# A change to a kernel

A Trainium2 kernel in raw Bass. Each change is traced through the code before it is run; then its result is given, and at the end why.

## The inputs

From the reference program:

~~~python
kernel_name = 'mk_prb_d1_jaxref_r2_9d93a5'
~~~

The reference program's inputs, by name, type and shape:

~~~text
L0_attn_x: float32 [2, 4096, 512]
L0_attn_A_ssm: float32 [512, 16]
L0_attn_B_ssm: float32 [512, 16]
L0_attn_C_ssm: float32 [512, 16]
L0_attn_D_ssm: float32 [512]
L0_attn_scale1: float32 [512]
L0_attn_scale2: float32 [512]
L0_attn_w1: float32 [512, 2048]
L0_attn_b1: float32 [2048]
L0_attn_w2: float32 [2048, 512]
L0_attn_b2: float32 [512]
L0_ffn_w_gate: float32 [1408, 512]
L0_ffn_w_up: float32 [1408, 512]
L0_ffn_w_down: float32 [512, 1408]
~~~

## The kernel

This version passes the check below. Parts that the changes do not touch are left out, as marked.

~~~python
from contextlib import ExitStack
import concourse.bass as bass
from concourse import mybir
ALU = mybir.AluOpType
ACT = mybir.ActivationFunctionType
F32 = mybir.dt.float32
F32R = mybir.dt.float32r
I32 = mybir.dt.int32
AX = mybir.AxisListType.X
P = 128
TOK = 8192
NT = TOK // P
D = 512
KD = D // P
FI = 1408
FF = 2048
NST = 16
# ... lines 18 to 32 stand in the diff
        + [("w", 27), ("w", 28), ("h", 1), ("w", 29), ("x", 1)] + [("w", i) for i in range(30, 34)])
NJ = len(HEAD)
JOBS = list(HEAD)
for _s in range(3, NSTEP + 1):
    JOBS.append(("h", _s - 1))
    if _s % 3 == 0 and _s // 3 < NT - 1:
        JOBS.append(("x", _s // 3 + 1))
JOF = {job: m for m, job in enumerate(JOBS)}
LASTJ = len(JOBS) - 1
# ... lines 42 to 50 left out
def turns(s):
    h = h_jobs(s - 1)[0]
    x = h_jobs(s - 2)[1]
    return [m for m in (h, x) if m is not None]
TURNS = list(range(NJ)) + [m for s in range(NSTEP + 2) for m in turns(s)]
TPOS = {m: n + 1 for n, m in enumerate(TURNS)}
# ... lines 57 to 63 left out
LOADS = [p for p in PLAN if p]
LOADAT = {p: n for n, p in enumerate(LOADS)}
LATER = PLAN[8:]
def plan_slice(s):
    def upto(s):
        return min(len(LATER), (len(LATER) * (s + 1) + S0 - 4) // (S0 - 3))
    return range(upto(s - 1) if s else 0, max(upto(s), upto(s - 1) if s else 0))
def job_width(m):
    kind, i = JOBS[m]
    if kind == "x" or (kind == "w" and i < 22):
        return 512
    return CW[(i - 22) // 4] if kind == "w" else CW[i % 3]
def build(nc, x, A, B, C, Dv, sc1, sc2, w1, b1, w2, b2, wg, wu, wd, cst, out):
# ... lines 77 to 83 stand in the diff
    r_V = nc.dram_tensor("r_V", [P, D * NST], F32, kind="Internal").ap()
    r_s = nc.dram_tensor("r_s", [3, D * NST], F32, kind="Internal").ap()
    with ExitStack() as ctx:
        def sbt(c, name, shape, dt=F32):
            return c.enter_context(nc.sbuf_tensor(name, shape, dt))
        def sem(name):
            return ctx.enter_context(nc.semaphore(name))
# ... lines 91 to 104 stand in the diff
        Wu = [sbt(actx, f"Wu{h}", [P, KD, FI], F32R) for h in range(2)]
        xin = sbt(actx, "xin", [P, 4, 512])
        src = sbt(actx, "src", [P, 2, 512])
        qa = sbt(actx, "qa", [P, 3, 512])
        qb = sbt(actx, "qb", [P, 2, 512])
        qs = sbt(actx, "qs", [P, 4, 2, 32])
        XT = [sbt(actx, f"XT{h}", [P, 2, KD, P], F32R) for h in range(2)]
        HT = [sbt(actx, f"HT{h}", [P, 2, 4, P], F32R) for h in range(2)]
        sg = sbt(actx, "sg", [P, 512])
        st6 = sbt(actx, "st6", [P, 2, 6])
# ... lines 115 to 120 stand in the diff
        kE = sbt(kctx, "kE", [P, 4, P + 1])
        kC = sbt(kctx, "kC", [P, 4, P])
        kW = sbt(kctx, "kW", [P, NST, P])
        kR = sbt(kctx, "kR", [P, 256])
        kvb = sbt(kctx, "kvb", [P, 4, 256])
        kve = sbt(kctx, "kve", [P, 4, 256])
        kctx.close()
        ub = sbt(pctx, "ub", [P, 32, 8, 16])
# ... lines 129 to 142 stand in the diff
        Wp = {}
        def piece(f):
            Wp[f] = [sbt(mctx, f"Wp{f}_{h}", [P, 2, D], F32R) for h in range(2)]
        for f in range(9, 14):
            piece(f)
        xl1 = sbt(mctx, "xl1", [P, D])
        yl1 = sbt(mctx, "yl1", [P, D])
# ... lines 150 to 168 left out
        zx, xl, yl = [zx0, zx1], [xl0, xl1], [yl0, yl1]
        PB, ACC = [bank[7], bank[4]], bank[0:4]
        mctx.close()
        s_mx, s_sc, s_rc, s_rw, s_pa, s_ab = sem("mx"), sem("sc"), sem("rc"), sem("rw"), sem("pa"), sem("ab")
        s_t, s_q, s_ph, s_tr, s_hi, s_lo, s_src = (
            sem("t"), sem("q"), sem("ph"), sem("tr"), sem("hi"), sem("lo"), sem("src"))
        s_g, s_gu, s_sg, s_dn, s_z = sem("g"), sem("gu"), sem("sg"), sem("dn"), sem("z")
# ... lines 176 to 192 stand in the diff
            return 0 if t < 4 else t % 2
        def before(t):
            return t - 1 if 1 <= t <= 4 else t - 2 if t >= 6 else None
        def w_dst(i):
            if i < 22:
                W = (Wg, Wu)[i % 2]
# ... lines 199 to 206 left out
        def job_dst(m):
            kind, i = JOBS[m]
# ... lines 209 to 226 left out
        def sync_program(e):
            def load_w(m):
                if m >= NJ or HEAD[m][0] == "h":
                    return
                kind, i = HEAD[m]
# ... lines 232 to 235 left out
            def px_load(n):
                if n >= len(LOADS):
                    return
                if n >= 4:
                    kind, t = LOADS[n - 4]
# ... lines 241 to 251 left out
            def kernel_w_out(j):
                if j % 8 == 7:
# ... lines 254 to 256 left out
                    e.dma_start(r_W[g * P:(g + 1) * P, o * P:(o + 8) * P],
                                kW[:, o:o + 8].rearrange("p n k -> p (n k)")).then_inc(d_rW[i % 2], 16)
            def kernel_row(g):
                e.wait_ge(s_kR, g + 1)
                e.dma_start(r_K[g * P:(g + 1) * P], kR[:]).then_inc(d_rK, 16)
            def u_out(t):
                if t % 8 == 7:
                    b = t // 8
# ... lines 265 to 290 stand in the diff
                else:
                    e.wait_ge(s_pa, (36, 37, 34, 35)[i] + 1)
                e.dma_start(xin[:, i % 4], xt[i]).then_inc(d_xs[i % 4], 16)
            def z_out(i):
# ... lines 295 to 306 stand in the diff
                e.wait_ge(s_hi, LASTJ + 1)
                e.wait_ge(s_lo, LASTJ + 1)
                e.wait_ge(s_ph, LASTJ + 1)
                for i in range(4):
                    e.wait_ge(d_zo[i], 16 * (NT // 4))
            def vectors():
                ssm_done()
                e.dma_start(b2r[:], bass.AP(b2.tensor, 0, [[0, P], [1, D]])).then_inc(d_cv[0], 16)
                e.dma_start(vec[:, 16:20], sc2.rearrange("(k p) -> p k", p=P), allow_slow_non_contiguous=True
# ... lines 316 to 335 left out
            def pre_load(t):
# ... lines 337 to 339 left out
                if t == 5:
                    e.wait_ge(s_dn, NSTEP)
                    e.wait_ge(s_gu, NSTEP)
                if p is not None:
                    e.wait_ge(s_hs, p + 1)
# ... lines 345 to 352 stand in the diff
                    e.wait_ge(s_zx0, t)
                e.dma_start(zl[:], r_Z[t]).then_inc(d_zl, 16)
            def prepare(t, part):
                if t >= NT:
                    return
                if part == 0 and t + 1 < NT:
                    z_load(t + 1)
                if part == 2:
                    if t < 4:
                        pre_load(t + 1)
                    elif t < NT - 2:
                        pre_load(t + 2)
            def window(s):
                i, k = s // 3, s - S0
                if s >= 5 and s % 3 == 2 and s <= NSTEP:
                    z_out(i - 1)
                for n in plan_slice(s):
                    if LATER[n]:
# ... lines 371 to 399 stand in the diff
                px_load(n)
            for m in range(NJ + 2):
# ... lines 402 to 410 left out
                if 4 <= m < 36:
                    h = m - 4
                    e.wait_ge(s_kVm, h + 1)
                    e.dma_start(r_V[:, h * 256:(h + 1) * 256], kve[:, h % 4]).then_inc(d_rV[h % 4], 16)
                if 0 <= j < 64:
                    kernel_w_out(j + 1)
                if m == 1:
# ... lines 418 to 426 stand in the diff
                if m == NJ - 1:
# ... lines 428 to 430 left out
            for s in range(NSTEP + 1):
                window(s)
                if s == PRE0 - 1:
# ... lines 434 to 456 left out
            for i in range(8):
# ... lines 458 to 473 stand in the diff
            def gu_half(s, bi, part=range(KD)):
                i, c = s // 3, s % 3
                n, o = CW[c], CO[c]
                W, bk = ((Wg, GB[s % 2]), (Wu, UB_[s % 2]))[bi]
                for k in part:
                    for p_, (xh, wh) in enumerate(PASSES):
                        if bi == 0 and k == 0 and p_ == 0:
                            e.wait_ge(s_lo, max(TPOS[JOF["x", i]], TPOS[WLAST]))
                            if s >= 2:
                                e.wait_ge(s_src, NSOURCE[JOF["h", s - 2]])
                        ins = e.matmul(bk[:, 0:n], XT[xh][:, i % 2, k, :], W[wh][:, k, o:o + n],
                                       start=(k == 0 and p_ == 0), stop=(k == KD - 1 and p_ == 2))
                        if k == KD - 1 and p_ == 2:
                            ins.then_inc((s_g, s_gu)[bi], 1)
            def down(s):
                i, c = s // 3, s % 3
                nk = CW[c] // P
                m = JOF["h", s]
                for k in range(nk):
                    for p_, (hh, wh) in enumerate(PASSES):
# ... lines 494 to 499 left out
                        ins = e.matmul(DNB[:], HT[hh][:, s % 2, k, :], Wd[wh][:, 4 * c + k, :],
                                       start=(c == 0 and k == 0 and p_ == 0),
                                       stop=(c == 2 and k == nk - 1 and p_ == 2))
                        if k == nk - 1 and p_ == 2:
                            ins.then_inc(s_dn, 1)
            def kernel_sum(j):
                g, n = j // NST, j % NST
                e.wait_ge(s_kC, j + 1)
                if g >= 2 and n == 0:
# ... lines 509 to 556 stand in the diff
                    e.wait_ge(s_z, NT)
                    e.wait_ge(s_lo, LASTJ + 1)
                else:
                    e.wait_ge(s_hlo, t - 1)
                for k in range(KD):
                    ins = e.matmul(T[:, k * P:(k + 1) * P], X[:, k * P:(k + 1) * P], ident,
                                   is_transpose=True, start=True, stop=True)
                ins.then_inc(s_hs, 1)
            def mlp1(n):
# ... lines 566 to 570 left out
                    e.wait_ge(s_gl, n - 1)
# ... lines 572 to 578 stand in the diff
                                       start=(k == 0 and p_ == 0), stop=(k == KD - 1 and p_ == 2))
                ins.then_inc(s_w1, 1)
            def mlp2(n):
# ... lines 582 to 585 left out
                if n == 0:
                    e.wait_ge(s_src, NSOURCE[JOF["h", NSTEP - 1]])
                for j in range(4):
                    if f == 0 and b:
                        e.wait_ge(s_o, 4 * (b - 1) + j + 1)
                    for p_, (gh, wh) in enumerate(PASSES):
                        ins = e.matmul(ACC[j][:], G2[gh][:, n % 2, j * P:(j + 1) * P], Wp[f][wh][:, 1, :],
# ... lines 593 to 625 left out
        def vector_program(e):
            n_rs = [0, 0]
            def rsqrt(which, s_step, v, y, t, s_end=None):
# ... lines 629 to 645 left out
                def best():
                    after()
                    ins = e.scalar_tensor_tensor(y, t, 1.5, y, ALU.add, ALU.mult)
# ... lines 649 to 666 left out
            def front(m, between=None):
                kind, i = JOBS[m]
# ... lines 669 to 684 left out
                if kind == "w":
                    e.wait_ge(s_rc, m + 1)
                    e.tensor_scalar(r_, r_, SHRINK, None, ALU.mult).then_inc(s_rw, 1)
            def mid_a(m):
                n = job_width(m)
                Aa, Bb = qa[:, m % 3, 0:n], qb[:, m % 2, 0:n]
                e.wait_ge(s_ab, m + 1)
                e.scalar_tensor_tensor(Aa, Bb, FLOOR, Aa, ALU.max, ALU.add).then_inc(s_t, 1)
            def mid_b(m):
                n = job_width(m)
                Aa, Bb = qa[:, m % 3, 0:n], qb[:, m % 2, 0:n]
                e.wait_ge(s_t, m + 1)
                e.scalar_tensor_tensor(Bb, Bb, FLOOR, Aa, ALU.max, ALU.subtract).then_inc(s_q, 1)
# ... lines 698 to 704 stand in the diff
                n = LOADAT["bn", t]
                e.wait_ge(d_px[n % 4], 16 * (n // 4 + 1))
# ... lines 707 to 711 left out
            def batch_rsqrt(b):
                v = rtmp[:, 0].rearrange("p (a c) -> p a c", a=2)
# ... lines 714 to 741 left out
            def kernel_heads():
# ... lines 743 to 753 left out
                e.reciprocal(ks[:, OM], ks[:, OM]).then_inc(s_kd, 1)
                e.wait_ge(s_kd, 5)
                e.scalar_tensor_tensor(ks[:, OM], ks[:, TH], 2.0, ks[:, OM], ALU.mult, ALU.mult).then_inc(s_kd, 1)
                e.wait_ge(s_kd, 6)
                e.wait_ge(d_kin[1], 16)
                e.tensor_tensor(ks[:, CF], ks[:, OM], kA[:, 1], ALU.mult).then_inc(s_kd, 1)
                e.wait_ge(s_kd, 7)
                e.wait_ge(d_kin[4], 16)
                e.tensor_tensor(ks[:, CF], ks[:, CF], kv[:, 1].unsqueeze(2).to_broadcast([P, 4, NST]), ALU.mult
                                ).then_inc(s_kd, 1)
                e.wait_ge(s_kd, 8)
                e.wait_ge(d_kin[2], 16)
                e.tensor_tensor(ks[:, CC], ks[:, CF], kA[:, 2], ALU.mult).then_inc(s_kd, 1)
# ... lines 767 to 782 stand in the diff
                e.wait_ge(d_xs[i % 4], 16 * (i // 4 + 1))
                e.tensor_tensor(xin[:, i % 4], DNB[:], xin[:, i % 4], ALU.add).then_inc(s_z, 1)
            todo = []
            def window(s):
                i, c = s // 3, s % 3
# ... lines 788 to 810 stand in the diff
                for n in plan_slice(s):
                    if not LATER[n]:
                        continue
                    kind, t = LATER[n]
                    if kind == "bn":
# ... lines 816 to 818 left out
                    if kind == "bn" and t % 8 == 7:
                        todo.extend(batch_rsqrt(t // 8))
                    if kind == "uw" or t == 15:
# ... lines 822 to 829 stand in the diff
                    hi, lo = Wp[f][0][:, r], Wp[f][1][:, r]
                    e.wait_ge(s_whi, n + 1)
                    e.tensor_tensor(lo, wst[:, n % 2], hi.bitcast(F32), ALU.subtract).then_inc(s_wlo, 1)
            def tile_add(t):
                X, Y = xl[slot(t)][:], yl[slot(t)][:]
                e.wait_ge(d_xl[t % 2], 16 * (t // 2 + 1))
# ... lines 836 to 842 stand in the diff
                ss, vv, yy, tt = (rs2[:, t % 2, i:i + 1] for i in range(4))
                e.wait_ge(s_sq, t + 1)
                e.tensor_scalar(vv, ss, 1.0 / D, 1e-6, ALU.mult, ALU.add).then_inc(s_r2, 1)
# ... lines 846 to 850 left out
                e.tensor_scalar(X, X, yy, None, ALU.mult).then_inc(s_hs0, 1)
            def tile_low(t):
                b, j = t // 4, t % 4
                T = bank[7] if t < 4 else [bank[5], bank[6]][t % 2]
                H = [hT[h][b % 2] for h in range(2)]
                e.wait_ge(s_hhi, t + 1)
                for k in range(KD):
                    ins = e.scalar_tensor_tensor(
# ... lines 859 to 882 left out
            for m in range(NJ + 2):
                if m < NJ:
                    kind, i = HEAD[m]
# ... lines 886 to 928 left out
        def scalar_program(e):
            def magnitude(m):
# ... lines 931 to 934 left out
                e.activation(qb[:, m % 2, 0:n], qa[:, m % 3, 0:n], ACT.Abs, scale=BIG).then_inc(s_ab, 1)
            def high(m):
# ... lines 937 to 943 stand in the diff
                if kind == "h" and i >= 2:
                    e.wait_ge(s_dn, i - 1)
                e.activation(hi, tin, ACT.Copy).then_inc(s_hi, 1)
            def silu(s):
# ... lines 948 to 951 left out
                e.activation(sg[:, 0:n], GB[s % 2][:, 0:n], ACT.Silu).then_inc(s_sg, 1)
            def kernel_heads():
                e.wait_ge(d_kin[0], 16)
                e.activation(ks[:, E0], kA[:, 0], ACT.Exp).then_inc(s_ka, 1)
                e.wait_ge(s_kd, 1)
                e.activation(ks[:, TH], ks[:, LAM], ACT.Tanh, scale=0.5).then_inc(s_ka, 1)
                e.activation(ks[:, A8], ks[:, LAM], ACT.Exp, scale=-128.0).then_inc(s_ka, 1)
            def kernel_taps(j):
# ... lines 960 to 970 stand in the diff
                    e.wait_ge(s_kd, 9)
                if j >= 4:
                    e.wait_ge(s_kK, j - 3)
                e.activation(kC[:, j % 4], kE[:, j % 4, 1:P + 1], ACT.Copy, scale=ks[:, CC, g, n:n + 1]
                             ).then_inc(s_kC, 1)
            def kernel_row(g):
                e.wait_ge(s_kK, g * NST + 16)
# ... lines 978 to 981 left out
                e.activation(kR[:, 0:P - 1], KB[g % 2][:, 0:P - 1], ACT.Copy).then_inc(s_kRa, 1)
                e.wait_ge(s_kRa, g + 1)
                e.activation(kR[:, P - 1:P], KB[g % 2][:, P - 1:P], ACT.Identity, bias=kv[:, 0, g:g + 1]
                             ).then_inc(s_kR, 1)
# ... lines 986 to 1008 stand in the diff
                if s == 2:
# ... lines 1010 to 1028 stand in the diff
                    e.wait_ge(d_wl[n % 2], 16 * (n // 2 + 1))
                    e.activation(Wp[f][0][:, r], wst[:, n % 2], ACT.Copy).then_inc(s_whi, 1)
            def tile_square(t):
# ... lines 1032 to 1034 left out
                e.activation(yl[slot(t)][:], xl[slot(t)][:], ACT.Square, accum_out=rs2[:, t % 2, 0:1]
                             ).then_inc(s_sq, 1)
            def tile_high(t):
                b, j = t // 4, t % 4
                T = bank[7] if t < 4 else [bank[5], bank[6]][t % 2]
                H = hT[0][b % 2]
# ... lines 1041 to 1050 left out
                for k in range(KD):
                    ins = e.activation(H[:, k, j * P:(j + 1) * P], T[:, k * P:(k + 1) * P], ACT.Copy,
                                       scale=vec[:, 16 + k:17 + k])
# ... lines 1054 to 1108 left out
        def gpsimd_program(e):
            def scaled(m):
                kind, i = JOBS[m]
# ... lines 1112 to 1118 left out
                e.tensor_tensor(blk(qa[:, m % 3, 0:n]), blk(job_src(m)), bc(qs[:, m % 4, 1, 0:n // 16], n // 16),
                                ALU.mult).then_inc(s_pa, 1)
            def dequant(m):
                n = job_width(m)
                e.wait_ge(s_q, m + 1)
                e.tensor_tensor(blk(qa[:, m % 3, 0:n]), blk(qb[:, m % 2, 0:n]), bc(qs[:, m % 4, 0, 0:n // 16], n // 16),
                                ALU.mult).then_inc(s_ph, 1)
            def kernel_w(j):
                if j % 2:
                    g, n = j // NST, j % NST
                    e.wait_ge(s_kE, j + 1)
                    if j == 1:
                        e.wait_ge(d_kin[2], 16)
# ... lines 1132 to 1152 stand in the diff
                h, x_ = h_jobs(s)
# ... lines 1154 to 1170 stand in the diff
                e.wait_ge(d_zl, 16 * (t + 1))
# ... lines 1172 to 1175 left out
                elif t == 4:
                    e.wait_ge(s_lo, LASTJ + 1)
                    e.wait_ge(s_z, NT)
                    for i in range(4):
                        e.wait_ge(d_zo[i], 16 * (NT // 4))
                e.tensor_tensor(zz, zl[:], b2r[:], ALU.add).then_inc(s_zx0, 1)
# ... lines 1182 to 1228 left out
def constants():
    import math
    import numpy as np
    c = np.zeros((P, C_N), np.float32)
    c[:, C_ID:C_ID + P] = np.eye(P, dtype=np.float32)
# ... lines 1234 to 1241 stand in the diff
    import concourse.bacc as _bacc
# ... lines 1243 to 1255 left out
~~~

## The check

Each version is built for the chip and then run in the instruction-level simulator with its race detector on. The run must end, and the outputs must be finite and agree with the reference within bounds. A version can fail by a data race, a semaphore race, a deadlock, NaN or inf, wrong values, a read of memory that it has not written, or a refusal by the build. The simulator fills memory that was never written with NaN and refuses most reads of bytes that still belong to an earlier tile.

## Change 1, to the kernel above

~~~diff
--- before.py
+++ after.py
@@ -18,15 +18,15 @@
 CW = [512, 512, 384]
 CO = [0, 512, 1024]
 NSTEP = 3 * NT
-NU = 64
+NV = 32
 NB = NT // 4
-S0 = 50
-PRE0 = S0 + 2 * NU + 2
+S0 = 112
+PRE0 = 180
 BIG = 4194304.0
 FLOOR = 1.5 * BIG
 SHRINK = 1.0 - 1.5 * 2.0 ** -22
 MAGIC = float(0x5F3759DF)
-C_ID, C_IOTA, C_DT, C_J, C_MASK, C_N = 0, 128, 257, 273, 274, 290
+C_ID, C_DT, C_J, C_MASK, C_IOTA, C_N = 0, 128, 144, 145, 149, 278
 E0, LAM, TH, OM, CF, CC, A8, NL = range(8)
 PASSES = ((0, 0), (0, 1), (1, 0))
 HEAD = ([("w", i) for i in range(22)] + [("x", 0)] + [("w", i) for i in range(22, 27)] + [("h", 0)]
@@ -77,7 +77,7 @@
     xt = x.rearrange("b (c t) d -> (b c) t d", t=P)
     ot = out.rearrange("b (c t) d -> (b c) t d", t=P)
     r_U = nc.dram_tensor("r_U", [32, P, NT, 16], F32, kind="Internal").ap()
-    r_Y = nc.dram_tensor("r_Y", [32, P, NT, 16], F32, kind="Internal").ap()
+    r_Y = nc.dram_tensor("r_Y", [16, P, P * 16], F32, kind="Internal").ap()
     r_Z = nc.dram_tensor("r_Z", [NT, P, D], F32, kind="Internal").ap()
     r_K = nc.dram_tensor("r_K", [D, 256], F32, kind="Internal").ap()
     r_W = nc.dram_tensor("r_W", [D, NST * P], F32, kind="Internal").ap()
@@ -91,14 +91,14 @@
         def sems(name, n):
             return [sem(f"{name}{i}") for i in range(n)]
         bank = [ctx.enter_context(nc.psum_tensor(f"bank{i}", [P, 512], F32)) for i in range(8)]
-        GB, UB_, TRB, DNB, SSB = [bank[0], bank[2]], [bank[1], bank[3]], [bank[4], bank[5]], bank[6], bank[7]
+        GB, UB_, TRB, DNB, SSB = [bank[0], bank[2]], [bank[1], bank[3]], bank[5], bank[6], [bank[4], bank[7]]
         KB = [bank[6], bank[7]]
-        cs = sbt(ctx, "cs", [P, C_N])
+        cs = sbt(ctx, "cs", [P, C_IOTA])
         ident = cs[:, C_ID:C_ID + P]
         mv = sbt(ctx, "mv", [P, NT, 2])
         rst = sbt(ctx, "rst", [P, 8, 2, 8])
-        rtmp = sbt(ctx, "rtmp", [P, 3, 16])
-        a128 = sbt(ctx, "a128", [P, NU])
+        rtmp = sbt(ctx, "rtmp", [P, 2, 16])
+        a128 = sbt(ctx, "a128", [P, 2 * NV])
         actx = ExitStack()
         Wd = [sbt(actx, f"Wd{h}", [P, 11, D], F32R) for h in range(2)]
         Wg = [sbt(actx, f"Wg{h}", [P, KD, FI], F32R) for h in range(2)]
@@ -115,6 +115,7 @@
         pctx = ExitStack()
         px = sbt(pctx, "px", [P, 4, D])
         kctx = ExitStack()
+        kI = sbt(kctx, "kI", [P, P + 1])
         kA = sbt(kctx, "kA", [P, 3, 4, NST])
         kv = sbt(kctx, "kv", [P, 2, 4])
         ks = sbt(kctx, "ks", [P, 8, 4, NST])
@@ -129,14 +130,14 @@
         pctx.close()
         sctx = ExitStack()
         base_ssm = nc.sbuf_base
-        sT = sbt(sctx, "sT", [P, 2, 8, P])
-        sV = sbt(sctx, "sV", [P, 2, P])
-        sW = sbt(sctx, "sW", [P, 2, P])
         sU = sbt(sctx, "sU", [P, NT, 16])
-        sUc = sbt(sctx, "sUc", [P, 16, NT])
-        sY = sbt(sctx, "sY", [P, NT, 16])
-        sS = sbt(sctx, "sS", [P, 16, 32])
-        sB = sbt(sctx, "sB", [P, 16, 32])
+        sUc = sbt(sctx, "sUc", [P, 2, 16, NT])
+        sT = sbt(sctx, "sT", [P, 2, 2, 4, P])
+        sV = sbt(sctx, "sV", [P, 2, 4, 2, NST])
+        sW = sbt(sctx, "sW", [P, 2, 2, P])
+        sY = sbt(sctx, "sY", [P, P, 16])
+        sS = sbt(sctx, "sS", [P, 4, 32])
+        sB = sbt(sctx, "sB", [P, 2, 4, 32])
         sctx.close()
         actx.close()
         mctx = ExitStack()
@@ -176,17 +177,17 @@
         s_bn, s_ba, s_rs, s_rb, s_uw = sem("bn"), sem("ba"), sem("rs"), sem("rb"), sem("uw")
         s_kd, s_ka, s_kE, s_kC, s_kK = sem("kd"), sem("ka"), sem("kE"), sem("kC"), sem("kK")
         s_kRa, s_kR, s_kWn, s_kVe, s_kVm = sem("kRa"), sem("kR"), sem("kWn"), sem("kVe"), sem("kVm")
-        s_uc, s_sT, s_e, s_scan, s_sb, s_y, s_yo, s_sBz = (
-            sem("uc"), sem("sT"), sem("e"), sem("scan"), sem("sb"), sem("y"), sem("yo"), sem("sBz"))
+        s_uc, s_e, s_scan, s_sb, s_y, s_yo, s_sz = (
+            sem("uc"), sem("e"), sem("scan"), sem("sb"), sem("y"), sem("yo"), sem("sz"))
         s_whi, s_wlo, s_xn, s_x1, s_sq, s_r2, s_hs0 = (
             sem("whi"), sem("wlo"), sem("xn"), sem("x1"), sem("sq"), sem("r2"), sem("hs0"))
         s_hs, s_hhi, s_hlo, s_zx0, s_zx1 = sem("hs"), sem("hhi"), sem("hlo"), sem("zx0"), sem("zx1")
         s_w1, s_gl, s_ghi, s_glo, s_w2, s_acc, s_o = (
             sem("w1"), sem("gl"), sem("ghi"), sem("glo"), sem("w2"), sem("acc"), sem("o"))
-        d_cs, d_kin, d_xin, d_px = sem("d_cs"), sems("d_kin", 5), sems("d_xin", 4), sems("d_px", 4)
+        d_cs, d_kin, d_xin, d_px = sem("d_cs"), sems("d_kin", 6), sems("d_xin", 4), sems("d_px", 4)
         d_rs, d_a128, d_rW, d_rK = sems("d_rs", 3), sem("d_a128"), sems("d_rW", 2), sem("d_rK")
         d_vb, d_ve, d_rV, d_uo = sems("d_vb", 4), sems("d_ve", 4), sems("d_rV", 4), sem("d_uo")
-        d_sU, d_sV, d_sW, d_sT, d_sYo = sem("d_sU"), sems("d_sV", 2), sems("d_sW", 2), sem("d_sT"), sem("d_sYo")
+        d_sU, d_sV, d_sW, d_sT, d_sYo = sem("d_sU"), sems("d_sV", 2), sems("d_sW", 2), sems("d_sT", 2), sem("d_sYo")
         d_xs, d_zo, d_cv, d_wl = sems("d_xs", 4), sems("d_zo", 4), sems("d_cv", 3), sems("d_wl", 2)
         d_xl, d_yl, d_zl, d_oo = sems("d_xl", 2), sems("d_yl", 2), sem("d_zl"), sems("d_oo", 8)
         def slot(t):
@@ -265,26 +266,42 @@
                     e.wait_ge(s_uw, t + 1)
                     e.dma_start(r_U[:, :, 8 * b:8 * b + 8, :].rearrange("g t c k -> t g (c k)"),
                                 ub[:].rearrange("p g c k -> p g (c k)")).then_inc(d_uo, 16)
-            def ssm_load(u):
-                g = u // 2
-                if u == 0:
-                    e.wait_ge(d_uo, 16 * 8)
-                if u % 2 == 0:
-                    if g:
-                        e.wait_ge(s_uc, g)
-                    e.dma_start(sU[:], r_U[g]).then_inc(d_sU, 16)
-                if u >= 2:
-                    e.wait_ge(s_y, u - 1)
-                e.dma_start(sV[:, u % 2], r_V[:, u * P:(u + 1) * P]).then_inc(d_sV[u % 2], 16)
-                e.dma_start(sW[:, u % 2], bass.AP(r_W.tensor, 8 * u * NST * P, [[P, P], [1, P]])
-                            ).then_inc(d_sW[u % 2], 16)
-            def ssm_load_t(u):
-                if u:
-                    e.wait_ge(s_sT, u)
+            def u_load(g):
+                if g:
+                    e.wait_ge(s_uc, g)
                 else:
                     e.wait_ge(d_uo, 16 * 8)
-                e.dma_start(sT[:, 0], bass.AP(r_K.tensor, 8 * u * 256, [[1, P], [256, 8], [1, P]])
-                            ).then_inc(d_sT, 16)
+                e.dma_start(sU[:], r_U[g]).then_inc(d_sU, 16)
+            def first_channel(v, h):
+                return 32 * (v // 2) + 8 * (v % 2) + 4 * h
+            def decay_load(n):
+                q, i, h = n // 8, n // 4 % 2, n % 4
+                e.wait_ge(d_rs[2], 16)
+                e.dma_start(a128[32 * q + 16 * i:32 * q + 16 * i + 16, h::4],
+                            bass.AP(r_s.tensor, 2 * D * NST + NST * (4 * h + q + 16 * i), [[1, NST], [32 * NST, 16]]),
+                            allow_slow_non_contiguous=True).then_inc(d_a128, 16)
+            def v_load(v):
+                for h in range(2):
+                    if v:
+                        e.wait_ge(s_e, 2 * v)
+                    else:
+                        e.wait_ge(d_uo, 16 * 8)
+                    for i in range(2):
+                        e.dma_start(sV[:, h, :, i], bass.AP(r_V.tensor, NST * (first_channel(v, h) + 16 * i),
+                                                            [[D * NST, P], [NST, 4], [1, NST]])).then_inc(d_sV[h], 16)
+            def tw_load(v):
+                if v:
+                    e.wait_ge(s_y, v)
+                else:
+                    e.wait_ge(s_sz, 2)
+                for h in range(2):
+                    for i in range(2):
+                        e.dma_start(sT[:, h, i], bass.AP(r_K.tensor, 256 * (first_channel(v, h) + 16 * i),
+                                                         [[1, P], [256, 4], [1, P]])).then_inc(d_sT[h], 16)
+                    for q in range(4):
+                        e.dma_start(sW[32 * q:32 * q + 32, h, q % 2],
+                                    bass.AP(r_W.tensor, NST * P * (first_channel(v, h) + q),
+                                            [[16 * NST * P, 2], [P, NST], [1, P]])).then_inc(d_sW[h], 16)
             def x_load(i):
                 if i >= 4:
                     e.wait_ge(d_zo[i % 4], 16 * (i // 4))
@@ -295,12 +312,12 @@
                 e.wait_ge(s_z, i + 1)
                 e.dma_start(r_Z[i], xin[:, i % 4]).then_inc(d_zo[i % 4], 16)
             def ssm_done():
-                e.wait_ge(s_y, NU)
-                e.wait_ge(s_yo, NU)
-                e.wait_ge(d_sYo, 16 * 32)
-                e.wait_ge(s_sb, NU)
+                e.wait_ge(s_y, NV)
+                e.wait_ge(s_yo, 2 * NV)
+                e.wait_ge(d_sYo, 16 * 16)
+                e.wait_ge(s_sb, 2 * NV)
                 e.wait_ge(s_uc, 32)
-                e.wait_ge(s_scan, NU)
+                e.wait_ge(s_scan, 2 * NV)
             def all_done():
                 e.wait_ge(s_z, NT)
                 e.wait_ge(s_dn, NSTEP)
@@ -345,8 +362,10 @@
                 e.dma_start(xl[k][:], xt[t]).then_inc(d_xl[t % 2], 16)
                 if p is not None:
                     e.wait_ge(s_sq, p + 1)
-                e.dma_start(yl[k][:].rearrange("p (g k) -> p g k", k=16),
-                            r_Y[:, :, t, :].rearrange("g t k -> t g k")).then_inc(d_yl[t % 2], 16)
+                for i in range(2):
+                    e.dma_start(yl[k][:].rearrange("p (g i k) -> p g i k", i=2, k=16)[:, :, i],
+                                bass.AP(r_Y.tensor, (64 * i + t) * P * 16, [[16, P], [P * P * 16, 16], [1, 16]])
+                                ).then_inc(d_yl[t % 2], 16)
             def z_load(t):
                 e.wait_ge(d_zo[t % 4], 16 * (t // 4 + 1))
                 if t:
@@ -371,29 +390,36 @@
                         px_load(LOADAT[LATER[n]] + 3)
                         if LATER[n][0] == "uw":
                             u_out(LATER[n][1])
+                if -40 <= k < -8:
+                    decay_load(k + 40)
                 if s == S0 - 2:
-                    ssm_load(0)
-                    ssm_load_t(0)
-                if s == S0 - 1:
-                    ssm_load(1)
-                if 0 <= k < 2 * NU:
-                    u = k // 2
-                    if k % 2 == 0:
-                        if u + 1 < NU:
-                            ssm_load_t(u + 1)
-                    else:
-                        if u % 2:
-                            e.wait_ge(s_yo, u + 1)
-                            e.dma_start(r_Y[u // 2], sY[:]).then_inc(d_sYo, 16)
-                        if u + 2 < NU:
-                            ssm_load(u + 2)
+                    u_load(0)
+                    v_load(0)
+                    tw_load(0)
+                    u_load(1)
+                if 0 <= k < 2 * NV:
+                    v = k // 2
+                    if k % 2 == 0 and v == 0:
+                        u_load(2)
+                    if k % 2 == 0 and v and v % 2 == 0:
+                        u_load(v + 1)
+                        if v + 2 < 32:
+                            u_load(v + 2)
+                    if k % 2:
+                        if v + 1 < NV:
+                            v_load(v + 1)
+                            tw_load(v + 1)
+                        if v % 2:
+                            e.wait_ge(s_yo, 2 * v + 2)
+                            e.dma_start(r_Y[v // 2], sY[:].rearrange("p t k -> p (t k)")).then_inc(d_sYo, 16)
                 if s >= 3 and s % 3 == 2 and i + 3 < NT:
                     x_load(i + 3)
-            e.dma_start(cs[:], cst).then_inc(d_cs, 16)
+            e.dma_start(cs[:], cst[:, 0:C_IOTA]).then_inc(d_cs, 16)
             for n, par in enumerate((A, B, C)):
                 e.dma_start(kA[:, n], par.rearrange("(g p) n -> p g n", p=P)).then_inc(d_kin[n], 16)
             e.dma_start(kv[:, 0], col(Dv), allow_slow_non_contiguous=True).then_inc(d_kin[3], 16)
             e.dma_start(kv[:, 1], col(sc1), allow_slow_non_contiguous=True).then_inc(d_kin[4], 16)
+            e.dma_start(kI[:], cst[:, C_IOTA:C_N]).then_inc(d_kin[5], 16)
             for m in range(3):
                 load_w(m)
             for n in range(3):
@@ -418,9 +444,6 @@
                     for n, (i, done, v) in enumerate(((NL, s_kd, 2), (CF, s_kd, 8), (A8, s_ka, 3))):
                         e.wait_ge(done, v)
                         e.dma_start(r_s[n].rearrange("(g p n) -> p g n", p=P, n=NST), ks[:, i]).then_inc(d_rs[n], 16)
-                    e.wait_ge(d_rs[2], 16)
-                    e.dma_start(a128[:], r_s[2].rearrange("(u r) -> r u", r=P), allow_slow_non_contiguous=True
-                                ).then_inc(d_a128, 16)
                     for h in range(3):
                         kernel_v_load(h)
                 load_w(m + 3)
@@ -458,16 +481,15 @@
                 e.wait_ge(d_oo[i], 16 * (NT // 8))
         def tensor_program(e):
             def turn(m):
-                T = TRB[m % 2]
                 nk = job_width(m) // P
                 for k in range(nk):
                     if k == 0:
                         e.wait_ge(s_ph, m + 1)
-                        if m < 2:
+                        if m == 0:
                             e.wait_ge(d_cs, 16)
                         else:
-                            e.wait_ge(s_lo, max(TPOS[m - 2], TPOS[m] - 2 if TPOS[m] > 2 else 1))
-                    ins = e.matmul(T[:, k * P:(k + 1) * P], qa[:, m % 3, k * P:(k + 1) * P], ident,
+                            e.wait_ge(s_lo, TPOS[m] - 1)
+                    ins = e.matmul(TRB[:, k * P:(k + 1) * P], qa[:, m % 3, k * P:(k + 1) * P], ident,
                                    is_transpose=True, start=True, stop=True)
                     if k == nk - 1:
                         ins.then_inc(s_tr, 1)
@@ -509,48 +531,66 @@
                     e.wait_ge(s_kR, g - 1)
                 e.matmul(KB[g % 2][:, 0:P], ident, kC[:, j % 4], start=(n == 0), stop=(n == NST - 1)
                          ).then_inc(s_kK, 1)
-            def ssm_e(u):
-                c0 = 8 * (u % 2)
-                e.wait_ge(s_uc, u // 2 + 1)
-                e.wait_ge(d_sV[u % 2], 16 * (u // 2 + 1))
-                if u:
-                    e.wait_ge(s_yo, u)
+            def ssm_states(v):
+                e.wait_ge(s_uc, 2 * (v // 2) + 2)
+                if v:
+                    e.wait_ge(s_yo, 2 * v)
                 else:
                     e.wait_ge(s_kR, 4)
-                e.matmul(SSB[:], sV[:, u % 2], sUc[:, c0:c0 + 8, :].rearrange("p c k -> p (c k)"),
-                         start=True, stop=True).then_inc(s_e, 1)
-            def ssm_y(u):
-                c0 = 8 * (u % 2)
-                e.wait_ge(s_sb, u + 1)
-                e.wait_ge(d_sW[u % 2], 16 * (u // 2 + 1))
-                e.matmul(SSB[:], sW[:, u % 2], sB[:].rearrange("p c k -> p (c k)"), start=True, stop=False,
-                         skip_group_check=True)
-                e.wait_ge(s_sT, u + 1)
-                for c in range(8):
-                    ins = e.matmul(SSB[:, 64 * c:64 * c + 64], sT[:, 1, c], sUc[:, c0 + c, :],
-                                   start=False, stop=(c == 7), skip_group_check=True)
+                for h in range(2):
+                    e.wait_ge(d_sV[h], 32 * (v + 1))
+                    for q in range(4):
+                        ins = e.matmul(SSB[0][32 * q:32 * q + 32, P * h:P * h + P],
+                                       sV[:, h, q].rearrange("p i n -> p (i n)"), sUc[:, :, 8 * (v % 2) + 4 * h + q, :],
+                                       start=True, stop=True, skip_group_check=True)
+                    ins.then_inc(s_e, 1)
+            def ssm_outputs(v):
+                if v:
+                    e.wait_ge(s_yo, 2 * v)
+                for r in (1, 0):
+                    if r == 0:
+                        e.wait_ge(s_scan, 2 * v + 2)
+                    for h in range(2):
+                        if r == 1:
+                            e.wait_ge(d_sT[h], 32 * (v + 1))
+                        for b in range(2):
+                            for i in range(2):
+                                c = 256 * h + P * b
+                                e.matmul(SSB[r][64 * i:64 * i + 64, c:c + P], sUc[:, i, 8 * (v % 2) + 4 * h + 2 * r + b, :],
+                                         sT[:, h, i, 2 * r + b, :], start=(h == 0 and b == 0), stop=False,
+                                         skip_group_check=True)
+                for h in range(2):
+                    e.wait_ge(s_sb, 2 * v + h + 1)
+                    e.wait_ge(d_sW[h], 64 * (v + 1))
+                    for r in range(2):
+                        for i in range(2):
+                            ins = e.matmul(SSB[r][64 * i:64 * i + 64, 256 * h:256 * h + 256],
+                                           sB[64 * r:64 * r + 64, h, 2 * i:2 * i + 2, :].rearrange("p b k -> p (b k)"),
+                                           sW[64 * r:64 * r + 64, h].rearrange("p b t -> p (b t)"),
+                                           start=False, stop=(h == 1), skip_group_check=True)
                 ins.then_inc(s_y, 1)
             def window(s):
                 k = s - S0
                 if 3 <= s < NSTEP:
                     gu_half(s, 0)
-                for m in turns(s):
+                for m in turns(s)[0:1]:
                     turn(m)
                 if 3 <= s < NSTEP:
                     gu_half(s, 1)
-                if 0 <= k < 2 * NU:
-                    if k % 2 == 0:
-                        ssm_e(k // 2)
-                    else:
-                        ssm_y(k // 2)
+                for m in turns(s)[1:]:
+                    turn(m)
+                if 0 <= k < 2 * NV and k % 2:
+                    ssm_outputs(k // 2)
                 if s >= 4:
                     down(s - 2)
+                if 0 <= k < 2 * NV and k % 2 == 0:
+                    ssm_states(k // 2)
             def h_turn(t):
                 X = xl[slot(t)]
                 T = bank[7] if t < 4 else [bank[5], bank[6]][t % 2]
                 e.wait_ge(s_hs0, t + 1)
                 if t == 0:
-                    e.wait_ge(s_yo, NU)
+                    e.wait_ge(s_yo, 2 * NV)
                 elif t < 4:
                     e.wait_ge(s_hlo, t)
                 elif t < 6:
@@ -572,7 +612,7 @@
                 if b == 0:
                     e.wait_ge(s_wlo, 2 * f + 1)
                 if n == 1:
-                    e.wait_ge(s_lo, LASTJ)
+                    e.wait_ge(s_yo, 2 * NV)
                 for k in range(KD):
                     for p_, (xh, wh) in enumerate(PASSES):
                         ins = e.matmul(bk[:], Wp[f][wh][:, 0, k * P:(k + 1) * P], hT[xh][b % 2][:, k, :],
@@ -698,7 +738,7 @@
             def low(m):
                 nk = job_width(m) // P
                 hi, lo = job_dst(m)
-                tin = TRB[m % 2][:, 0:nk * P].rearrange("p (k c) -> p k c", c=P)
+                tin = TRB[:, 0:nk * P].rearrange("p (k c) -> p k c", c=P)
                 e.wait_ge(s_hi, TPOS[m])
                 e.tensor_tensor(lo, tin, hi.bitcast(F32), ALU.subtract).then_inc(s_lo, 1)
             def stats(t):
@@ -767,16 +807,17 @@
                 e.wait_ge(d_kin[3], 16)
                 e.tensor_tensor(kv[:, 0], kv[:, 0], kv[:, 1], ALU.mult).then_inc(s_kd, 1)
                 e.memset(kR[:], 0.0).then_inc(s_kd, 1)
-            def ssm_scan(u):
-                e.wait_ge(s_e, u + 1)
-                if u:
-                    e.wait_ge(s_sb, u)
+            def ssm_scan(v, h):
+                w = 2 * v + h
+                e.wait_ge(s_e, 2 * v + 2)
+                if w:
+                    e.wait_ge(s_sb, w)
                 else:
-                    e.wait_ge(d_a128, 16)
+                    e.wait_ge(d_a128, 16 * 32)
                     e.wait_ge(d_uo, 16 * 8)
-                for s in range(16):
-                    ins = e.tensor_tensor_scan(sS[:, s, :], a128[:, u:u + 1].to_broadcast([P, 32]),
-                                               SSB[:, 32 * s:32 * s + 32], 0.0, ALU.mult, ALU.add)
+                for k in range(4):
+                    ins = e.tensor_tensor_scan(sS[:, k, :], a128[:, w:w + 1].to_broadcast([P, 32]),
+                                               SSB[0][:, P * h + 32 * k:P * h + 32 * k + 32], 0.0, ALU.mult, ALU.add)
                 ins.then_inc(s_scan, 1)
             def z_add(i):
                 e.wait_ge(s_dn, 3 * i + 3)
@@ -788,23 +829,31 @@
                 k = s - S0
                 h, x_ = h_jobs(s)
                 fronted = h_jobs(s - 1)[1]
+                outputs = 0 <= k < 2 * NV and k % 2
                 if s == NSTEP:
                     for m in turns(s):
                         low(m)
                 if h is not None:
                     h_mult(s - 1)
                     front(h)
+                if outputs:
+                    ssm_scan(k // 2, 0)
                 if s >= 5 and c == 2 and s <= NSTEP:
                     z_add(i - 1)
                 if s != NSTEP:
-                    for m in turns(s):
+                    for m in turns(s)[0:1]:
                         low(m)
+                if outputs:
+                    ssm_scan(k // 2, 1)
                 if fronted is not None:
                     mid_a(fronted)
                     mid_b(fronted)
                 if h is not None:
                     mid_a(h)
                     mid_b(h)
+                if s != NSTEP:
+                    for m in turns(s)[1:]:
+                        low(m)
                 if x_ is not None:
                     x_norm(x_, (i + 1) % 4, lambda: e.wait_ge(d_xs[(i + 1) % 4], 16 * ((i + 1) // 4 + 1)))
                     front(x_)
@@ -822,8 +871,6 @@
                         for step in todo[0:2]:
                             step()
                         del todo[0:2]
-                if 0 <= k < 2 * NU and k % 2 == 0:
-                    ssm_scan(k // 2)
             def w_low(f):
                 for r in range(2):
                     n = 2 * f + r
@@ -836,7 +883,7 @@
                 e.tensor_scalar(X, X, mv[:, t, 0:1], rst[:, t // 8, 0, t % 8:t % 8 + 1], ALU.subtract, ALU.mult
                                 ).then_inc(s_xn, 1)
                 e.wait_ge(s_xn, t + 1)
-                e.wait_ge(d_yl[t % 2], 16 * (t // 2 + 1))
+                e.wait_ge(d_yl[t % 2], 32 * (t // 2 + 1))
                 e.tensor_tensor(X, X, Y, ALU.add).then_inc(s_x1, 1)
             def tile_root(t):
                 X = xl[slot(t)][:]
@@ -937,7 +984,7 @@
                 kind, i = JOBS[m]
                 nk = job_width(m) // P
                 hi, _ = job_dst(m)
-                tin = TRB[m % 2][:, 0:nk * P].rearrange("p (k c) -> p k c", c=P)
+                tin = TRB[:, 0:nk * P].rearrange("p (k c) -> p k c", c=P)
                 e.wait_ge(s_tr, TPOS[m])
                 if kind == "x" and i >= 2:
                     e.wait_ge(s_gu, 3 * (i - 2) + 3)
@@ -960,11 +1007,11 @@
                 g, n = j // NST, j % NST
                 if j == 0:
                     e.wait_ge(s_kd, 2)
-                    e.wait_ge(d_cs, 16)
+                    e.wait_ge(d_kin[5], 16)
                 if j >= 4:
                     e.wait_ge(s_kC, j - 3)
                     e.wait_ge(s_kWn, ((j - 4) | 1) // 2 + 1)
-                e.activation(kE[:, j % 4], cs[:, C_IOTA:C_IOTA + P + 1], ACT.Exp, scale=ks[:, NL, g, n:n + 1]
+                e.activation(kE[:, j % 4], kI[:], ACT.Exp, scale=ks[:, NL, g, n:n + 1]
                              ).then_inc(s_kE, 1)
                 e.wait_ge(s_kE, j + 1)
                 if j == 0:
@@ -986,23 +1033,19 @@
             def kernel_v(h):
                 e.wait_ge(d_vb[h % 4], 16 * (h // 4 + 1))
                 e.activation(kvb[:, h % 4], kvb[:, h % 4], ACT.Exp, scale=cs[:, C_J:C_J + 1]).then_inc(s_kVe, 1)
-            def ssm_a(u):
-                if u % 2 == 0:
-                    e.wait_ge(d_sU, 16 * (u // 2 + 1))
-                    if u:
-                        e.wait_ge(s_y, u)
-                    e.activation(sUc[:].rearrange("p c k -> p k c"), sU[:], ACT.Copy).then_inc(s_uc, 1)
-                e.wait_ge(d_sT, 16 * (u + 1))
-                if u:
-                    e.wait_ge(s_y, u)
-                e.activation(sT[:, 1], sT[:, 0, :, ::-1], ACT.Copy).then_inc(s_sT, 1)
-            def ssm_yo(u):
-                c0 = 8 * (u % 2)
-                e.wait_ge(s_y, u + 1)
-                if u >= 2:
-                    e.wait_ge(d_sYo, 16 * (u // 2))
-                e.activation(sY[:, :, c0:c0 + 8].rearrange("p k c -> p c k"),
-                             SSB[:].rearrange("p (c k) -> p c k", c=8), ACT.Copy).then_inc(s_yo, 1)
+            def ssm_inputs(g):
+                e.wait_ge(d_sU, 16 * (g + 1))
+                if g >= 2:
+                    e.wait_ge(s_y, 2 * (g // 2))
+                e.activation(sUc[:, g % 2].rearrange("p c k -> p k c"), sU[:], ACT.Copy).then_inc(s_uc, 1)
+            def ssm_result(v):
+                e.wait_ge(s_y, v + 1)
+                if v % 2 == 0 and v:
+                    e.wait_ge(d_sYo, 16 * (v // 2))
+                to = sY[:].rearrange("p t (j h r b) -> p j r h b t", j=2, h=2, r=2, b=2)
+                for r in range(2):
+                    e.activation(to[:, v % 2, r], SSB[r][:].rearrange("p (h b t) -> p h b t", h=2, b=2)[:, :, :, ::-1],
+                                 ACT.Copy).then_inc(s_yo, 1)
             def window(s):
                 k = s - S0
                 h, x_ = h_jobs(s)
@@ -1010,19 +1053,22 @@
                     silu(2)
                 if 3 <= s < NSTEP:
                     silu(s)
-                for m in turns(s):
+                for m in turns(s)[0:1]:
                     high(m)
                 if h is not None:
                     magnitude(h)
-                if k == 0:
-                    ssm_a(0)
+                for m in turns(s)[1:]:
+                    high(m)
+                if k == -1:
+                    ssm_inputs(0)
+                if 0 <= k < 2 * NV and k % 4 == 0:
+                    ssm_inputs(k // 2 + 1)
                 if x_ is not None:
                     magnitude(x_)
-                if 0 <= k < 2 * NU and k % 2:
-                    u = k // 2
-                    ssm_yo(u)
-                    if u + 1 < NU:
-                        ssm_a(u + 1)
+                if 0 <= k < 2 * NV and k % 2:
+                    ssm_result(k // 2)
+                    if k % 4 == 3 and k < 2 * NV - 1:
+                        ssm_inputs(k // 2 + 1)
             def w_high(f):
                 for r in range(2):
                     n = 2 * f + r
@@ -1132,21 +1178,22 @@
                     if j >= 16:
                         i = j // 8 - 2
                         e.wait_ge(d_rW[i % 2], 16 * (i // 2 + 1))
-                    e.tensor_tensor(kW[:, n - 1:n + 1], kE[:, j % 4 - 1:j % 4 + 1, P - 1::-1],
+                    e.tensor_tensor(kW[:, n - 1:n + 1], kE[:, j % 4 - 1:j % 4 + 1, 0:P],
                                     kA[:, 2, g, n - 1:n + 1].unsqueeze(2).to_broadcast([P, 2, P]), ALU.mult
                                     ).then_inc(s_kWn, 1)
             def kernel_v(h):
                 e.wait_ge(s_kVe, h + 1)
                 e.wait_ge(d_ve[h % 4], 16 * (h // 4 + 1))
                 e.tensor_tensor(kve[:, h % 4], kve[:, h % 4], kvb[:, h % 4], ALU.mult).then_inc(s_kVm, 1)
-            def ssm_mask(u):
-                e.wait_ge(s_scan, u + 1)
-                if u:
-                    e.wait_ge(s_y, u)
+            def ssm_mask(v, h):
+                w = 2 * v + h
+                e.wait_ge(s_scan, w + 1)
+                if v:
+                    e.wait_ge(s_y, v)
                 else:
-                    e.wait_ge(s_sBz, 1)
-                e.tensor_tensor(sB[:, :, 1:32], sS[:, :, 0:31],
-                                cs[:, C_MASK:C_MASK + 16].unsqueeze(2).to_broadcast([P, 16, 31]), ALU.mult
+                    e.wait_ge(s_sz, 2)
+                e.tensor_tensor(sB[:, h, :, 1:32], sS[:, :, 0:31],
+                                cs[:, C_MASK:C_MASK + 4].unsqueeze(2).to_broadcast([P, 4, 31]), ALU.mult
                                 ).then_inc(s_sb, 1)
             def window(s):
                 k = s - S0
@@ -1154,17 +1201,19 @@
                 fronted = h_jobs(s - 1)[1]
                 if h is not None:
                     scaled(h)
+                if 0 <= k < 2 * NV and k % 2:
+                    ssm_mask(k // 2, 0)
+                    ssm_mask(k // 2, 1)
                 if fronted is not None:
                     dequant(fronted)
                 if h is not None:
                     dequant(h)
-                if k == 0:
+                if k == -2:
                     e.wait_ge(d_uo, 16 * 8)
-                    e.memset(sB[:], 0.0).then_inc(s_sBz, 1)
+                    e.memset(sB[:], 0.0).then_inc(s_sz, 1)
+                    e.memset(sW[:], 0.0).then_inc(s_sz, 1)
                 if x_ is not None:
                     scaled(x_)
-                if 0 <= k < 2 * NU and k % 2 == 0:
-                    ssm_mask(k // 2)
             def tile_z(t):
                 b, j = t // 4, t % 4
                 zz = zx[b % 2][:, j]
@@ -1234,8 +1283,8 @@
     c[:, C_IOTA:C_IOTA + P + 1] = P - np.arange(P + 1, dtype=np.float32)
     c[:, C_DT:C_DT + NST] = np.exp(np.linspace(math.log(0.001), math.log(0.1), NST)).astype(np.float32)
     c[:, C_J] = 127 - np.arange(P)
-    for j in range(16):
-        c[:, C_MASK + j] = (np.arange(P) // 16 == j // 2)
+    for j in range(4):
+        c[:, C_MASK + j] = (np.arange(P) // 16 % 2 == j // 2)
     return c
 def kernel(**inputs):
     import numpy as _np
~~~

### Trace

1. Hunks in order.
 - Constants: NU=64 becomes NV=32, S0=112, PRE0=180; `cst` columns are reordered.
 - r_Y becomes [16, P, P*16].
 - Banks: TRB is bank 5 alone, SSB is banks 4 and 7. `cs` shrinks, rtmp loses a plane, a128 stays [P,64].
 - `kI` is added; the SSM tiles get new shapes.
 - Semaphores: s_sT and s_sBz go; s_sz, d_kin[5] and two d_sT appear.
 - Sync: u_load, decay_load, v_load, tw_load, new ssm_done counts, split yl load.
 - Tensor: single-bank turn, ssm_states, ssm_outputs, reordered window, mlp1 wait.
 - Vector, Scalar, GpSimd: scan, result and mask per (v,h); window order; kW no longer reversed; mask of 4 columns.

2. Constants: C_DT 128..143, C_J 144, C_MASK 145..148, C_IOTA 149..277. `cs` takes 0:149 and `kI` 149:278, which is 129 columns. Closed.

3. Space, bytes per partition.
 - The three weight pairs take 135168; xin through st6 take 42032; cs 596, mv 512, rst 512, rtmp 128, a128 256. Sum 179204.
 - SSM: 4096+8192+8192+1024+2048+8192+512+1024=33280. The px plus kctx stack is 8192+24884=33076.
 - Peak is 212484 against about 212,800 (about 208 KiB), leaving about 300; 32-byte padding costs about 28. Fits.
 - Whether a left-out line indexes rtmp plane 2 cannot be seen.

4. Overlays. sY, sS and sB lie over kvb and kve; is v preparation finished there? First accesses are ordered by `e.wait_ge(d_uo, 16 * 8)`, in Sync and before the GpSimd memsets. The old sV load read r_V behind that same wait, so r_V's completion must already be ordered ahead of it; the line is left out. kve's last reads are those r_V stores, and kvb's precede them.

5. ACT drops its d_cs wait in kernel_taps, yet kernel_v reads `cs[:, C_J:C_J + 1]`. Is that a race? ACT's `high(0)` waits s_tr from a turn that waited `d_cs`. The kvb load's source also depends on `s_kd` 2, computed from the C_DT columns. Ordered by either chain; kI has `d_kin[5]`.

6. Decay columns: w=2v+h, partition 32q+16i+n. decay_load gives channel 4(w%4)+q+16i+32(w//4); first_channel gives 32(v//2)+8(v%2)+4h, plus 16i+q. For v=1,h=1: w=3, both 12+q+16i. The 32 DMAs make 512, matching `16 * 32`.

7. ssm_states: stationary [128,32], moving [128,2,64], output [32,128] at partition 32q, column 128h. Columns are (i', 64 chunks). Scan k covers 32 chunks, so k//2=i'; the mask `p // 16 % 2 == j // 2` keeps i=i'. Every matmul has start=True and none accumulates, so clearing a quadrant's bits harms nothing. The moving operand has one dimension more than the output; element counts agree at 128. A builder check on rank cannot be seen.

8. ssm_outputs bits. For each r and i, the h=0,b=0 matmul has start=True and clears 64 partitions of the bank. The others find clear bits and overwrite; the carry matmuls then add. The Trainium skill's PSUM page states this per bank and quadrant rule. Row tiles of the carry matmuls: r=0 (rows 0-63) writes only bank 4, and r=1 (rows 64-127) only bank 7, so these two 64-row tiles never meet in one bank.

9. Time order. kE column t' holds exponent 128-t', now unreversed in kW; `sT` holds K[p+t']. Both outputs are at t'=127-t, and ssm_result reads `[:, :, :, ::-1]`. For t=0 the W exponent is 1, and K index p+127 is lag 0 at p=0. Consistent. The sW rows of q fill only block q%2; the other block is zero from `memset(sW)`, ordered by `s_sz` 2 before tw_load(0).

10. sW load: destination [32,128], source [2,16,128], 4096 elements each, in matching order i,n,t. The ranks differ, unlike the other DMAs printed. The Trainium skill does not say whether that is refused.

11. Output layout: sY partition 64i+chunk, channel 8j+4h+2r+b within 16. The yl load reads (64i+t)*2048 with strides 16, P*P*16 and 1 into channel 32g+16i+k. Two DMAs per tile match `32 * (t // 2 + 1)`.

12. Load counts: per v and h, d_sV 32, d_sT 32, d_sW 64, as waited. Could v+1 fill v's count? v_load(v+1) waits s_e 2(v+1), and tw_load(v+1) waits s_y v+1; both follow the consumers. No.

13. u loads. Sync at s=110 issues 0 and then holds for s_uc 1 before 1; ACT raises it at s=111. Does ACT need Sync's remaining s=110 work? Only x_load(39) remains, and x_norm of tile 39 comes at s=114. k=0 loads 2; k=4 loads 3 and 4; k=60 loads 31. ACT: inputs 1 at k=0, 2 at k=3, 3 at k=4, 31 at k=60. Reuse waits `s_y` 2*(g//2): input 2 needs 2, reached at k=3.

14. Odd-window cycle? PE runs turn(h), gu, turn(x), then outputs. Scan 0 needs s_e from the window before; scan 1 follows `low(turns[0])`, which needs ACT high and PE's already issued turn. GpSimd scaled(h) precedes the masks, so ACT magnitude(h) and Vector mid_a(h) proceed. turn(x) needs only low(h). z_add needs s_dn 3i, whose last down ran a window earlier. Sync waits on s_y and s_yo of that window. No cycle appears. Last trip k=63: s=175, before PRE0.

15. Bank reuse. turn waits `s_lo` TPOS-1, hence high too, because low waits s_hi. Bank 4: r=0 waits `s_scan` 2v+2; states wait `s_yo` 2v. Bank 7: PE already waited `s_kR` 4. Afterwards, mlp1 n=1 on bank 4 and h_turn 0 on bank 7 wait s_yo 64. sS reuse waits `s_sb` w; sB waits `s_y` v.

16. Nothing printed fails. The riskiest access is the r=0 overwrite of bank 4 under the scan, closed by `e.wait_ge(s_scan, 2 * v + 2)`. Remaining doubt is the builder's view of the unequal ranks and the unseen lines. A pass is forecast.

Verdict before the run: it passes the check (chance of passing: 73 in 100).

### Result

The version passed the check. It also gave the right result on a Trainium2 chip.

## Why change 1 passed

A near version failed with a data race:

~~~text
PsumBankConflict: PSUM bank conflict (core 0): DVE READ(bank4) and the earlier PE WRITE(bank4) both use PSUM bank 4, partitions 0-31, and nothing orders them: the earlier instruction is PE instruction #4693 and engine DVE is only synchronized with PE instructions through #4692.
Prior Instruction I-7932 :  PE Matmult wait:S[d_sV1]>=32 out=[dt.float32@bank4_set+128:[[512, 32], [1, 128]]] in=[dt.float32@sUc_set+256:[[2048, 128], [1024, 2], [1, 64]], dt.float32@sV_set+128:[[256, 128], [1, 32]]] start_tensor_calc=True stop_tensor_calc=True tile_size=(128, 32) tile_position=(0, 0) 
[cut]
~~~

From that version to this one:

~~~diff
--- before.py
+++ after.py
@@ -810,5 +810,5 @@
             def ssm_scan(v, h):
                 w = 2 * v + h
-                e.wait_ge(s_e, w + 1)
+                e.wait_ge(s_e, 2 * v + 2)
                 if w:
                     e.wait_ge(s_sb, w)
@@ -1179,5 +1179,5 @@
                         i = j // 8 - 2
                         e.wait_ge(d_rW[i % 2], 16 * (i // 2 + 1))
-                    e.tensor_tensor(kW[:, n - 1:n + 1], kE[:, j % 4 - 1:j % 4 + 1, P - 1::-1],
+                    e.tensor_tensor(kW[:, n - 1:n + 1], kE[:, j % 4 - 1:j % 4 + 1, 0:P],
                                     kA[:, 2, g, n - 1:n + 1].unsqueeze(2).to_broadcast([P, 2, P]), ALU.mult
                                     ).then_inc(s_kWn, 1)
~~~

The place most easily broken is bank 4 between `ssm_states` and `ssm_scan`. Both halves h write `SSB[0][32 * q:32 * q + 32, P * h:P * h + P]`: the same bank and the same four quadrants, in different columns. `ins.then_inc(s_e, 1)` runs once per h, so a count of `2 * v + 1` says only that half 0 has landed.

The near version's scan of h=0 waited `w + 1`, which is that count. Its message names a PE matmul waiting `S[d_sV1]>=32` and writing `bank4_set+128`: h=1, v=0, q=0. DVE was synchronized only through #4692, and this matmul is #4693. The DVE instruction is not printed; it is likely one of the scans of `ssm_scan(0, 0)`.

This version's `e.wait_ge(s_e, 2 * v + 2)` holds both scans until both halves are written. The deciding rule is on the Trainium skill's PSUM page and agrees with the message: two engines on one bank and quadrant collide even at disjoint columns. Next, `e.wait_ge(s_scan, 2 * v + 2)` keeps the outputs off bank 4 until both scans have read it.

The other differing hunk sets the time order of `kW`, not this conflict; its effect alone is not run.

The trace in hindsight. The forecast was right. No step that the forecast rests on is false. Step 1 has one slip: it lists the result as per (v,h), but `ssm_result(v)` runs once per v, with one activation for each r. The deciding access was passed over, however: step 14 says only "Scan 0 needs s_e from the window before", and steps 15 and 16 close bank 4 with the later `s_scan` wait. No step asks whether half 1's matmuls may still write bank 4 while scan 0 reads half 0, so the line `2 * v + 2` on `s_e` was never tested. Step 9 does close the near version's other differing hunk.

The pass settles the doubts of steps 3, 7 and 10 for this build: space and rtmp, operand rank, and the sW load. Steps 4 and 5 rested partly on left-out lines (the r_V order and the place of ACT's kernel_v), and step 13's window 114 on the unseen `h_jobs`.

To carry over. When a change puts two matmul groups in disjoint columns of one PSUM bank and quadrant, and the later group does not wait for the first reader on another engine, check that this reader waits for the last group's count, not only for the group whose columns it reads.
